# A change to a kernel

A Trainium2 kernel in raw Bass. Each change is traced through the code before it is run; then its result is given, and at the end why.

## The inputs

From the reference program:

~~~python
kernel_name = 'mk_adj_ffn_d1_adj_r2_bff4db'
_drawn_inputs = setup_inputs
def setup_inputs(seed: int=0):
    np.random.seed(seed)
    _w = jnp.asarray
    def _rec_inputs():
        import jax
        import jax.numpy as jnp
        _gk = jax.random.key(seed)
        x = -0.0002928 + 1 * jax.random.normal(jax.random.fold_in(_gk, 1), (64, 128, 128), jnp.float32)
        _w = (1.0 + jnp.arange(128, dtype=jnp.float32)) ** (-0.5)
        _w = _w / _w.mean()
        _pij = jnp.clip(0.03125 * _w[:, None] * _w[None, :], 0.0, 1.0)
        _a = jax.random.uniform(jax.random.fold_in(_gk, 2), (64, 128, 128)) < _pij
        adj = _a.astype(jnp.int32)
        return (x, adj)
    x, adj = _rec_inputs()
    def _L0_gnn_setup():
        import jax, jax.numpy as jnp
        import numpy as np
        ALPHA = 0.2
        NEG_BIG = -9000000000000000.0
        key = jax.random.key(seed)
        k1, k2, k3, k4 = jax.random.split(key, 4)
        B, N, Fin, Fout = (8, 1024, 128, 128)
        h = jax.random.normal(k1, (B, N, Fin), dtype=jnp.float32)
        adj = jax.random.randint(k2, (B, N, N), 0, 2, dtype=jnp.int32)
        gain = 1.414
        limW = gain * np.sqrt(6.0 / (Fin + Fout))
        W = jax.random.uniform(k3, (Fin, Fout), dtype=jnp.float32, minval=-limW, maxval=limW)
        lima = gain * np.sqrt(6.0 / (2 * Fout + 1))
        a = jax.random.uniform(k4, (2 * Fout, 1), dtype=jnp.float32, minval=-lima, maxval=lima)
        return {'h': h, 'adj': adj, 'W': W, 'a': a}
    _L0_gnn_all = _L0_gnn_setup()
    _L0_gnn_in = {k: v for k, v in _L0_gnn_all.items() if k in ('W', 'a')}
    del _L0_gnn_all
    def _L0_ffn_setup():
        import jax, jax.numpy as jnp
        import numpy as np
        D_MODEL = 128
        N_EXPERTS = 16
        HIDDEN = 256
        SCALE = 0.02
        key = jax.random.key(seed)
        ks = jax.random.split(key, 5)
        x = jax.random.normal(ks[0], (4, 4096, D_MODEL), dtype=jnp.float32)
        gate_w = jax.random.normal(ks[1], (D_MODEL, N_EXPERTS), dtype=jnp.float32) * SCALE
        gate_b = jnp.zeros((N_EXPERTS,), dtype=jnp.float32)
        w1 = jax.random.normal(ks[2], (N_EXPERTS, D_MODEL, HIDDEN), dtype=jnp.float32) * SCALE
        w2 = jax.random.normal(ks[3], (N_EXPERTS, D_MODEL, HIDDEN), dtype=jnp.float32) * SCALE
        w3 = jax.random.normal(ks[4], (N_EXPERTS, HIDDEN, D_MODEL), dtype=jnp.float32) * SCALE
        return {'x': x, 'gate_w': gate_w, 'gate_b': gate_b, 'w1': w1, 'w2': w2, 'w3': w3}
    _L0_ffn_all = _L0_ffn_setup()
    _L0_ffn_in = {k: v for k, v in _L0_ffn_all.items() if k in ('gate_w', 'gate_b', 'w1', 'w2', 'w3')}
    del _L0_ffn_all
    return {'x': x, 'adj': adj, 'L0_gnn_W': _L0_gnn_in['W'], 'L0_gnn_a': _L0_gnn_in['a'], 'L0_ffn_gate_w': _L0_ffn_in['gate_w'], 'L0_ffn_gate_b': _L0_ffn_in['gate_b'], 'L0_ffn_w1': _L0_ffn_in['w1'], 'L0_ffn_w2': _L0_ffn_in['w2'], 'L0_ffn_w3': _L0_ffn_in['w3']}
def setup_inputs(seed=0):
    import zlib
    import numpy as np
    out = dict(_drawn_inputs(seed))
    spreads = {'L0_ffn_gate_b': (0.0, 0.8)}
    factors = {'L0_ffn_gate_w': 8.0, 'L0_ffn_w1': 8.0, 'L0_ffn_w2': 8.0, 'L0_ffn_w3': 8.0}
    for name, (base, spread) in spreads.items():
        noise = np.random.default_rng([zlib.crc32(name.encode()), seed]).standard_normal(out[name].shape)
        drawn = base * np.exp(spread * noise) if base else spread * noise
        out[name] = jnp.asarray(drawn.astype(out[name].dtype))
    for name, factor in factors.items():
        out[name] = (out[name] * factor).astype(out[name].dtype)
    return out
~~~

## The kernel

This version passes the check below. Parts that the changes do not touch are left out, as marked.

~~~python
from contextlib import ExitStack
import concourse.bass as bass
from concourse import mybir
F32 = mybir.dt.float32
F32R = mybir.dt.float32r
F16 = mybir.dt.float16
BF16 = mybir.dt.bfloat16
I32 = mybir.dt.int32
U32 = mybir.dt.uint32
ALU = mybir.AluOpType
ACT = mybir.ActivationFunctionType
AX_X = mybir.AxisListType.X
P = 128
EPS = 1e-5
ALPHA = 0.2
NEG_BIG = -9000000000000000.0
def gnn_moe_kernel(nc, x, adj, gnn_w, gnn_a, gate_w, gate_b, w1, w2, w3, out):
    B, N, D = x.shape
    E, _, H = w1.shape
    assert N == P and D == P and H == 2 * P and E == 16
    Q = 4
    GROUPS = B // Q
    A = 4
    H_EARLY = 3
    PAYS = 4
    TOKENS = B * N
    K = 2
    REGION = TOKENS + P
    assert REGION % P == 0
    NOWHERE = K * TOKENS
    ROW = D + 4
    U = 28
    U_OWN = 16
    TILES = K * TOKENS // P + E - 1
    COUNT_BASE = REGION // P
    CHUNKS = 8
    C = B // CHUNKS
    PER_CHUNK = GROUPS // CHUNKS
    EARLY = 2
    SEGS = 2 + CHUNKS - 1 - EARLY
    EARLY_TILES = ((EARLY + 1) * C * P * K - E * (P - 1)) // P + 1
    HIDT_BY_ACT = 86
    RES = 3
    GATES_AT = 80
    RES_AT = (90, 90, 90, 106, 122, 138, TILES, TILES)
    ADD_AT = (86, 94, 102, 110, 118, 130, TILES + 3, TILES + 3)
    def last_tile_of(chunk):
        return -(-(chunk + 1) * C * P * K // P) + E - 2
    STORE_AT = tuple(a + C + 14 for a in ADD_AT)
    assert STORE_AT[CHUNKS - 4] < TILES <= STORE_AT[CHUNKS - 3] and RES_AT[CHUNKS - 3] < TILES == RES_AT[CHUNKS - 2]
    for c in range(CHUNKS):
        assert RES_AT[c] - U < ADD_AT[c]
        if c >= RES:
            assert ADD_AT[c - RES] + C <= ADD_AT[c]
    W3_BEHIND = 3
    R = 4
    rows_dram = nc.dram_tensor("dispatched_rows", [E * REGION + P, ROW], F32).ap()
    result_dram = nc.dram_tensor("expert_results", [K * TOKENS, D], F32).ap()
    ctx = ExitStack()
    with ctx:
        def sb(name, shape, dt):
            return ctx.enter_context(nc.sbuf_tensor(name, shape, dt))
        def sem(name):
            return ctx.enter_context(nc.semaphore(name))
        bank = [ctx.enter_context(nc.psum_tensor(f"bank{i}", [P, 512], F32)) for i in range(8)]
        hT_ps, z_ps, wh_ps, pT_ps, o_ps, h2T_ps, logit_ps, rank_ps = bank
        xT_ps, mlp_ps, gT_ps, y_ps = bank[0:2], bank[2:4], bank[4:6], bank[6:8]
        x_all = sb("x_all", [P, B * D], F32)
        W = 4 * H
        w12_split = sb("w12_split", [P, E * W], F32R)
# ... lines 71 to 73 left out
        before = sb("before", [P, P], F16)
        after = sb("after", [P, P], F16)
# ... lines 76 to 99 left out
        spare = sb("spare", [P, (U - U_OWN) * (ROW + D)], F32)
        h = spare[:, 0:Q * D]
        hT = spare[:, Q * D:Q * (D + N)]
        mask = spare[:, Q * (D + N):Q * (D + 2 * N)].bitcast(BF16).rearrange("p (s n) -> p s n", s=2)
        wh_at = (U - U_OWN) * ROW
        assert wh_at >= Q * (D + 2 * N) and wh_at + 2 * Q * D <= (U - U_OWN) * (ROW + D)
        wh = spare[:, wh_at:wh_at + 2 * Q * D].rearrange("p (s n) -> p s n", s=2)
        rows_spare = spare[:, 0:(U - U_OWN) * ROW].rearrange("p (u r) -> p u r", r=ROW)
        y_spare = spare[:, wh_at:(U - U_OWN) * (ROW + D)].rearrange("p (u r) -> p u r", r=D)
        work = sb("work", [P, 12 * Q * N], F32)
        assert 12 * Q * N == RES * K * C * D
        relu_z = work[:, 0 * Q * N:1 * Q * N]
        neg_e = work[:, 1 * Q * N:2 * Q * N]
        neg_max = sb("neg_max", [P, 2, Q], F32)
        prob = work[:, 2 * Q * N:3 * Q * N]
        row_sum = sb("row_sum", [P, 2, Q], F32)
        inv_sum = sb("inv_sum", [P, Q], F32)
        probT = work[:, 3 * Q * N:4 * Q * N]
        v1m = work[:, 4 * Q * N:5 * Q * N]
        exp_v = work[:, 5 * Q * N:6 * Q * N]
        pre = work[:, 6 * Q * N:7 * Q * N]
        pay = sb("pay", [P, PAYS, K, Q, ROW], F32)
        h2T = work[:, 7 * Q * N:8 * Q * N]
        adj_s = work[:, 8 * Q * N:12 * Q * N].bitcast(I32).rearrange("p (a n) -> p a n", a=A)
        top = sb("top", [P, Q, 8], F32)
        top_i = sb("top_i", [P, Q, 8], U32)
# ... lines 126 to 130 left out
        pos = sb("pos", [P, PAYS, K, Q], I32)
        gate = sb("gate", [P, K, B], F32)
        tanh_gap = sb("tanh_gap", [P, B], F32)
        end_i = sb("end_i", [P, E], I32)
        upto = sb("upto", [P, SEGS, E], F32)
        cnt_i = sb("cnt_i", [P, SEGS, E], I32)
        ntile_i = sb("ntile_i", [P, SEGS, E], I32)
        ntile = sb("ntile", [P, SEGS, E], F32)
        fresh = sb("fresh", [P, SEGS, E], F32)
        ones_e = sb("ones_e", [P, SEGS * E], F32)
        last_tile = sb("last_tile", [P, SEGS * E], F32)
        ahead = sb("ahead", [P, SEGS * E], F32)
        start_at = sb("start_at", [P, SEGS * E + 1], F32)
        jump = sb("jump", [P, SEGS * E], F32)
        passed = sb("passed", [P, 2, SEGS * E], F32)
        passed_jump = sb("passed_jump", [P, 2, SEGS * E], F32)
        n_passed = sb("n_passed", [P, 2], F32)
        jumped = sb("jumped", [P, 2], F32)
        n_passed_i = sb("n_passed_i", [P, 2], I32)
        row_f = sb("row_f", [P, 2], F32)
        table_e = sb("table_e", [P, 2], I32)
        table_r = sb("table_r", [P, 2], I32)
        full_i = sb("full_i", [P, E], I32)
        full = sb("full", [P, E], F32)
        full_end = sb("full_end", [P, E], F32)
        over = sb("over", [P, E], F32)
        over_full = sb("over_full", [P, E], F32)
        n_over = sb("n_over", [P, 1], F32)
# ... lines 159 to 168 left out
        y = sb("y", [P, U_OWN, D], F32)
        res = work[:, :].rearrange("p (s k n) -> p s k n", s=RES, k=K)
        x_in = [sem(f"x_in{i}") for i in range(A)]
        gnn_in = sem("gnn_in")
# ... lines 173 to 179 left out
        y_out = [sem(f"y_out{i}") for i in range(U)]
        res_in = [[sem(f"res_in{i}_{k}") for k in range(K)] for i in range(RES)]
        out_done = sem("out_done")
        pool_const = sem("pool_const")
        dve_const = sem("dve_const")
# ... lines 185 to 226 left out
        rank_of_done = sem("rank_of_done")
        rest_done = sem("rest_done")
        end_done = sem("end_done")
        tab_step = sem("tab_step")
# ... lines 231 to 240 left out
        hid_done = sem("hid_done")
        hidT_done = sem("hidT_done")
        hidT_copied = sem("hidT_copied")
        y_done = sem("y_done")
        y_copied = sem("y_copied")
        first_added = sem("first_added")
        sum_done = sem("sum_done")
        def wait(eng, s, value):
            if not isinstance(value, int) or value > 0:
                eng.wait_ge(s, value)
        def valid(n, end):
            return 0 <= n < end
        def iterations(body):
            for it in range(-2, GROUPS + 2):
                body(it, it % 2)
        def tiles(body, first):
            for n in range(first, TILES + W3_BEHIND):
                body(n)
        def rows_at(n, first, last):
            j = n % U
            return rows[:, j, first:last] if j < U_OWN else rows_spare[:, j - U_OWN, first:last]
        def y_at(n):
            j = n % U
            return y[:, j, :] if j < U_OWN else y_spare[:, j - U_OWN, :]
        def table_at(early, table, n):
            if n < EARLY_TILES:
                return early[n:n + 1, 0:1]
            return table[n % P:n % P + 1, n // P:n // P + 1]
        def slot_sent(g):
            return 16 * Q * (g // PAYS)
        def cols(t, g, n=Q * D):
            return t[:, bass.ds(g * n, n)]
        def fill_up(eng, first, end):
            ends = [eng.alloc_register(f"end{e}") for e in range(first, end)]
            eng.wait_ge(end_done, 1)
            eng.reg_load(ends, end_i[0:1, first:end])
            for reg in ends:
                row = eng.snap(reg, donate=True, min_val=0, max_val=E * REGION - P)
                eng.dma_start(rows_dram[bass.ds(row, P), :], zero_rows[:, :]).then_inc(filled, 16)
        block = ctx.enter_context(nc.Block())
        @block.sync
        def _(sp):
            x_v = x.rearrange("b n f -> n b f")
            adj_v = adj.rearrange("b n m -> n b m")
            def load_x(g):
                sp.dma_start(x_all[:, g * Q * D:(g + 1) * Q * D].rearrange("p (q f) -> p q f", q=Q),
                             x_v[:, g * Q:(g + 1) * Q, :]).then_inc(x_in[g % A], 16)
            def load_adj(g):
                wait(sp, mask_done, g - A + 1)
                sp.dma_start(adj_s[:, g % A, :].rearrange("p (q m) -> p q m", q=Q),
                             adj_v[:, g * Q:(g + 1) * Q, :]).then_inc(adj_in[g % A], 16)
            def load_weights(e):
                for k, w in enumerate((w1, w2)):
                    sp.dma_start(w12_split[:, e * W + (2 + k) * H:e * W + (3 + k) * H].bitcast(F32),
                                 w[e, :, :]).then_inc(w12_in[e % (E // 2)], 16)
                sp.dma_start(w3s[:, e * (2 * D):(e + 1) * (2 * D)].rearrange("p (c d) -> p c d", c=2),
                             w3[e, :, :].rearrange("(c p) d -> p c d", c=2)).then_inc(w3_in, 16)
            load_x(0)
            sp.dma_start(gw[:, :], gnn_w).then_inc(gnn_in, 16)
            sp.dma_start(a_col[:, :], gnn_a.rearrange("(k f) o -> f (k o)", k=2),
                         allow_slow_non_contiguous=True).then_inc(gnn_in, 16)
            load_adj(0)
# ... lines 303 to 307 left out
            load_adj(3)
            sp.dma_start(gate_ws[:, :], gate_w).then_inc(gate_in, 16)
            for q in range(Q):
                sp.dma_start(bias_row[:, q, :], gate_b.rearrange("(a e) -> a e", a=1)).then_inc(gate_in, 16)
            assert E == GROUPS
            for g in range(A, GROUPS):
                load_adj(g)
                load_x(g)
                load_weights(g - A)
            for e in range(E - A, E):
                load_weights(e)
            sp.wait_ge(pool_const, 1)
            sp.wait_ge(dve_const, 1)
            sp.dma_start(rows_dram[E * REGION:E * REGION + P, :], zero_rows[:, :]).then_inc(filled, 16)
            def load_rows(n):
                trip, j = divmod(n, U)
                if n == EARLY_TILES:
                    sp.wait_ge(table_done, 1)
                first = sp.value_load(table_at(early_r, table_r, n), min_val=0, max_val=E * REGION)
                if n == 0:
                    wait_scattered((EARLY + 1) * PER_CHUNK)
                if n == EARLY_TILES:
                    sp.wait_ge(filled, 16 * (E + 1))
                    wait_scattered(GROUPS)
                wait(sp, y_out[j], trip * 16)
                sp.dma_start(rows_at(n, 0, ROW), rows_dram[bass.ds(first, P), :]).then_inc(rows_in[j], 16)
            def wait_scattered(groups):
                for slot in range(PAYS):
                    for k in range(K):
                        sp.wait_ge(scattered[slot][k], 16 * Q * ((groups - 1 - slot) // PAYS + 1))
            res_v = result_dram.rearrange("(k n b) d -> n k b d", k=K, n=N)
            def wait_results(last):
                for j in range(U):
                    wait(sp, y_out[j], ((last - j) // U + 1) * 16)
            def load_results(c):
                wait_results(min(last_tile_of(max(c, EARLY)), TILES - 1))
                wait(sp, sum_done, c - RES + 1)
                for k in range(K):
                    sp.dma_start(res[:, c % RES, k, :].rearrange("p (b d) -> p b d", b=C),
                                 res_v[:, k, c * C:(c + 1) * C, :]).then_inc(res_in[c % RES][k], 16)
            out_v = out.rearrange("b n f -> n b f")
            def store(c):
                sp.wait_ge(sum_done, c + 1)
                sp.dma_start(out_v[:, c * C:(c + 1) * C, :],
                             x_all[:, c * C * D:(c + 1) * C * D].rearrange("p (b f) -> p b f", b=C)).then_inc(out_done, 16)
            sp.wait_ge(early_done, 1)
            for n in range(TILES):
                if n == U_OWN:
                    sp.wait_ge(wh_done, GROUPS)
                load_rows(n)
                if n == U - 1:
                    fill_up(sp, 0, E // 2)
                    fill_up(sp, E // 2, E)
                for c in range(CHUNKS):
                    if RES_AT[c] == n:
                        load_results(c)
                    if STORE_AT[c] == n:
                        store(c)
            store(CHUNKS - 3)
            load_results(CHUNKS - 2)
            store(CHUNKS - 2)
            load_results(CHUNKS - 1)
            store(CHUNKS - 1)
            sp.wait_ge(out_done, 16 * CHUNKS)
        @block.gpsimd
        def _(pool):
            nc.gpsimd.memset(ident[:, :], 0.0)
            nc.gpsimd.memset(ones_h[:, :], 1.0)
            nc.gpsimd.memset(after[:, :], 1.0)
            nc.gpsimd.memset(before[:, :], 1.0).then_inc(pool_const, 1)
            pool.wait_ge(pool_const, 1)
            nc.gpsimd.affine_select(out=ident[:, :], in_=ident[:, :], compare_op=ALU.not_equal, fill=1.0,
                                    base=0, pattern=[[-1, P]], channel_multiplier=1)
            nc.gpsimd.affine_select(out=before[:, :], in_=before[:, :], compare_op=ALU.is_gt, fill=0.0,
# ... lines 382 to 391 left out
            def scatter(g, slot):
                wait(pool, pos_done, g + 1)
                wait(pool, pay1_done, g + 1)
                for k in range(K):
                    for q in range(Q):
                        nc.gpsimd.indirect_dma_start(
                            out=rows_dram, out_offset=bass.IndirectOffsetOnAxis(
                                ap=pos[:, slot, k, q:q + 1].bitcast(U32), axis=0),
                            in_=pay[:, slot, k, q, :], in_offset=None,
                        ).then_inc(scattered[slot][k], 16)
            for g in range(GROUPS):
                scatter(g, g % PAYS)
            for n in range(TILES):
                pool.wait_ge(y_copied, n + 1)
                nc.gpsimd.indirect_dma_start(
# ... lines 407 to 411 left out
        def _(pe):
# ... lines 413 to 421 left out
            def normalised_transposed(g):
                pe.wait_ge(pay0_done, g + 1)
                wait(pe, h2T_copied, g)
                for q in range(Q):
                    last = nc.tensor.transpose(h2T_ps[:, q * N:(q + 1) * N], pay[:, g % PAYS, 0, q, 0:D], ident[:, :])
                last.then_inc(h2T_done, 1)
            def logits(g):
                if g == 0:
                    pe.wait_ge(gate_in, 16 * (1 + Q))
                pe.wait_ge(h2T_copied, g + 1)
                wait(pe, top_i_done, g)
                nc.tensor.matmul(logit_ps[:, 0:Q * E], ones_row[:, :], bias_row[:, :, :], start=True, stop=False,
                                 skip_group_check=True)
                for q in range(Q):
                    last = nc.tensor.matmul(logit_ps[:, q * E:(q + 1) * E], h2T[:, q * N:(q + 1) * N],
                                            gate_ws[:, :], start=False, stop=(q == Q - 1), skip_group_check=True)
                last.then_inc(logit_done, 1)
            def ranks(g):
                if g == 0:
                    nc.tensor.matmul(rank_ps[:, 0:Q * E], ones_h[:, :],
                                     count[:, :].unsqueeze(1).to_broadcast([P, Q, E]),
                                     start=True, stop=False, skip_group_check=True)
                pe.wait_ge(chosen_done, g + 1)
                nc.tensor.matmul(rank_ps[:, 0:Q * E], before[:, :], chosen_h[:, g % 2, :, :], start=False, stop=False,
                                 skip_group_check=True)
                for r in range(1, Q):
                    last = nc.tensor.matmul(rank_ps[:, r * E:Q * E], ones_h[:, :], chosen_h[:, g % 2, 0:Q - r, :],
                                            start=False, stop=(r == Q - 1), skip_group_check=True)
                last.then_inc(rank_done, 1)
            def rest_of_group(g):
                pe.wait_ge(rank_of_done, g + 1)
                last = nc.tensor.matmul(rank_ps[:, 0:Q * E], after[:, :], chosen_h[:, g % 2, :, :], start=False, stop=False,
                                        skip_group_check=True)
                for r in range(1, Q):
                    last = nc.tensor.matmul(rank_ps[:, 0:(Q - r) * E], ones_h[:, :], chosen_h[:, g % 2, r:Q, :],
                                            start=False, stop=(r == Q - 1), skip_group_check=True)
                last.then_inc(rest_done, 1)
            expert_reg = [pe.alloc_register(f"expert{j}") for j in range(16)]
            def load_expert(n):
                if n == EARLY_TILES:
                    pe.wait_ge(table_done, 1)
                pe.reg_load(expert_reg[n % 16], table_at(early_e, table_e, n))
            def expert(n):
                return pe.snap(expert_reg[n % 16], min_val=0, max_val=E - 1)
            def third_layer(n):
                w = w3s[:, bass.ds(expert(n) * (2 * D), 2 * D)]
                pe.wait_ge(hidT_copied, n + 1)
                if n == 0:
                    pe.wait_ge(top_i_done, GROUPS)
                if n == 1:
                    pe.wait_ge(end_done, 1)
                wait(pe, y_copied, n - 1)
                for c in range(2):
                    last = nc.tensor.matmul(y_ps[n % 2][:, 0:D], hidT[:, n % R, c * P:(c + 1) * P],
                                            w[:, c * D:(c + 1) * D], start=(c == 0), stop=(c == 1))
                last.then_inc(y_done, 1)
            def tile(step):
                n = step + 2
                if valid(n, TILES):
                    pe.wait_ge(rows_in[n % U], n // U * 16 + 16)
                    nc.tensor.transpose(xT_ps[n % 2][:, 0:P], rows_at(n, 0, D), ident[:, :]).then_inc(xT_done, 1)
                n = step - W3_BEHIND
                if 2 <= n < TILES:
                    third_layer(n)
                n = step - 1
                if valid(n, TILES):
                    pe.wait_ge(hid_done, n + 1)
                    if n == 1:
                        pe.wait_ge(h2T_copied, GROUPS)
                    for c in range(2):
                        last = nc.tensor.transpose(gT_ps[n % 2][:, c * P:(c + 1) * P],
                                                   hid[:, n % 2, c * P:(c + 1) * P], ident[:, :])
                    last.then_inc(hidT_done, 1)
                n = step + 1
                if valid(n, TILES):
                    w = w12_split[:, bass.ds(expert(n) * W, W)]
                    pe.wait_ge(xT_lo_done, n + 1)
                    for k, (rows_part, w_part) in enumerate(((xT_hi, 0), (xT_lo, 0), (xT_hi, 2 * H))):
                        last = nc.tensor.matmul(mlp_ps[n % 2][:, :], rows_part[:, n % 2, :], w[:, w_part:w_part + 2 * H],
                                                start=(k == 0), stop=(k == 2))
                    last.then_inc(mlp_done, 1)
                n = step + 2
                if valid(n, TILES) and n > 0:
                    load_expert(n)
# ... lines 506 to 586 left out
        def _(act):
# ... lines 588 to 592 left out
            def copy_transposed(g):
                act.wait_ge(h2T_done, g + 1)
                wait(act, logit_done, g)
                nc.scalar.activation(h2T[:, :], h2T_ps[:, :], ACT.Copy).then_inc(h2T_copied, 1)
            def tile(step):
                n = step
                if valid(n, TILES):
                    act.wait_ge(mlp_done, n + 1)
                    wait(act, hid_done, n - 1)
                    nc.scalar.activation(silu[:, n % 2, :], mlp_ps[n % 2][:, 0:H], ACT.Silu).then_inc(silu_done, 1)
                n = step + 2
                if valid(n, TILES):
                    act.wait_ge(xT_done, n + 1)
                    wait(act, mlp_done, n - 1)
                    nc.scalar.activation(xT_hi[:, n % 2, :], xT_ps[n % 2][:, 0:P], ACT.Copy).then_inc(xT_hi_done, 1)
                n = step - W3_BEHIND
                if valid(n, TILES):
                    act.wait_ge(y_done, n + 1)
                    wait(act, y_out[n % U], n // U * 16)
                    nc.scalar.activation(y_at(n), y_ps[n % 2][:, 0:D], ACT.Copy).then_inc(y_copied, 1)
                n = step - 1
                if HIDT_BY_ACT <= n < TILES:
                    if n == HIDT_BY_ACT:
                        act.wait_ge(hidT_copied, n)
                    act.wait_ge(hidT_done, n + 1)
                    wait(act, y_done, n - R + 1)
                    nc.scalar.activation(hidT[:, n % R, :], gT_ps[n % 2][:, 0:H], ACT.Copy).then_inc(hidT_copied, 1)
                if step == GATES_AT:
                    act.wait_ge(gap_done, GROUPS)
                    nc.scalar.activation(tanh_gap[:, :], gap[:, :], ACT.Tanh, scale=0.5).then_inc(gap_tanh, 1)
            def body(it, s):
# ... lines 624 to 686 left out
                if valid(g, GROUPS):
                    act.wait_ge(rstd_done, g + 5)
                    wait(act, scattered[g % PAYS][0], slot_sent(g))
                    for q in range(Q):
                        last = nc.scalar.activation(pay[:, g % PAYS, 0, q, 0:D], x_all[:, bass.ds(g * (Q * D) + q * D, D)],
                                                    ACT.Identity, bias=shift[:, q:q + 1], scale=rstd[:, q:q + 1])
                    last.then_inc(pay0_done, 1)
# ... lines 694 to 698 left out
        def _(dve):
# ... lines 700 to 702 left out
            nc.vector.memset(mv[:, :, :], 1.0)
            nc.vector.memset(pay[:, :, :, :, D + 1:ROW], 0.0)
            nc.vector.memset(zero_rows[:, 0:D], 0.0)
            nc.vector.memset(zero_rows[:, D:ROW].bitcast(I32), NOWHERE).then_inc(dve_const, 1)
            dve.wait_ge(pool_const, 2)
            nc.vector.tensor_copy(ident_b[:, :], ident[:, :])
            nc.vector.tensor_scalar(region_no[:, :], expert_no[:, :], float(REGION), None, ALU.mult)
            dve.wait_ge(gnn_in, 32)
            for k in range(2):
                last = nc.vector.tensor_copy(a_rep[:, k, :], a_col[:, k:k + 1].to_broadcast([P, P]))
            last.then_inc(a_spread, 1)
            def keep_count(c):
                dve.wait_ge(rest_done, (c + 1) * PER_CHUNK)
                if c == EARLY:
                    nc.vector.tensor_copy(upto[:, 0, :], rank_ps[:, 0:E])
                return nc.vector.tensor_copy(upto[:, 1 + c - EARLY, :], rank_ps[:, 0:E])
            def second_copy(g):
                dve.wait_ge(pay0_done, g + 1)
                wait(dve, scattered[g % PAYS][1], slot_sent(g))
                nc.vector.tensor_copy(pay[:, g % PAYS, 1, :, 0:D], pay[:, g % PAYS, 0, :, 0:D])
                nc.vector.tensor_copy(pay[:, g % PAYS, :, :, D].bitcast(I32), dest_all[:, :, bass.ds(g * Q, Q)])\
                    .then_inc(pay1_done, 1)
            def positions(g):
                dve.wait_ge(rank_done, g + 1)
                nc.vector.tensor_tensor(
                    rank_of[:, :, :, :],
                    rank_ps[:, 0:Q * E].rearrange("p (q e) -> p q e", q=Q).unsqueeze(1).to_broadcast([P, K, Q, E]),
                    chosen[:, :, :, :], ALU.mult).then_inc(rank_of_done, 1)
                dve.wait_ge(rank_of_done, g + 1)
                nc.vector.tensor_reduce(pos[:, g % PAYS, :, :], rank_of[:, :, :, :], AX_X, ALU.max).then_inc(pos_done, 1)
            def choices(g):
                dve.wait_ge(logit_done, g + 1)
                for q in range(Q):
                    last = nc.vector.max(top[:, q, :], logit_ps[:, q * E:(q + 1) * E])
                last.then_inc(top_done, 1)
                dve.wait_ge(top_done, g + 1)
                for q in range(Q):
                    last = nc.vector.max_index(top_i[:, q, :], top[:, q, :], logit_ps[:, q * E:(q + 1) * E])
                last.then_inc(top_i_done, 1)
                nc.vector.tensor_tensor(gap[:, g * Q:(g + 1) * Q], top[:, :, 1], top[:, :, 0], ALU.subtract)\
                    .then_inc(gap_done, 1)
                dve.wait_ge(top_i_done, g + 1)
                nc.vector.tensor_tensor(
                    chosen[:, :, :, :],
                    expert_no[:, :].unsqueeze(1).unsqueeze(1).to_broadcast([P, K, Q, E]),
                    top_i[:, :, 0:K].rearrange("p q k -> p k q").unsqueeze(3).to_broadcast([P, K, Q, E]),
                    ALU.is_equal).then_inc(each_chosen, 1)
                dve.wait_ge(each_chosen, g + 1)
                wait(dve, rank_done, g)
                nc.vector.tensor_tensor(chosen_h[:, g % 2, :, :], chosen[:, 0, :, :], chosen[:, 1, :, :], ALU.add)\
                    .then_inc(chosen_done, 1)
            def full_tiles():
                nc.vector.tensor_tensor(full_i[:, :], upto[:, 0, :], region_no[:, :], ALU.subtract).then_inc(early_step, 1)
                dve.wait_ge(early_step, 1)
                nc.vector.tensor_scalar(full_i[:, :], full_i[:, :], 7, None, ALU.arith_shift_right).then_inc(early_step, 1)
                dve.wait_ge(early_step, 2)
                nc.vector.tensor_copy(full[:, :], full_i[:, :]).then_inc(early_step, 1)
            def ends_of_full():
                dve.wait_ge(early_step, 3)
                nc.vector.tensor_tensor_scan(full_end[:, :], ones_e[:, 0:E], full[:, :], 0.0, ALU.mult, ALU.add)\
                    .then_inc(early_step, 1)
                dve.wait_ge(early_step, 4)
                nc.vector.tensor_tensor(over[:, :], tile_no[:, 0:1].to_broadcast([P, E]), full_end[:, :], ALU.is_ge)\
                    .then_inc(early_step, 1)
            def experts_over():
                dve.wait_ge(early_step, 5)
                nc.vector.tensor_tensor(over_full[:, :], over[:, :], full[:, :], ALU.mult)
                nc.vector.tensor_reduce(n_over[:, :], over[:, :], AX_X, ALU.add).then_inc(early_step, 1)
                dve.wait_ge(early_step, 6)
                nc.vector.tensor_reduce(n_skip[:, :], over_full[:, :], AX_X, ALU.add)
                nc.vector.tensor_scalar(over_row[:, :], n_over[:, :], float(REGION), None, ALU.mult)
                nc.vector.tensor_copy(early_e[:, :], n_over[:, :]).then_inc(early_step, 1)
            def early_rows():
                dve.wait_ge(early_step, 7)
                nc.vector.tensor_tensor(n_skip[:, :], tile_no[:, 0:1], n_skip[:, :], ALU.subtract).then_inc(early_step, 1)
                dve.wait_ge(early_step, 8)
                nc.vector.scalar_tensor_tensor(early_r[:, :], n_skip[:, :], float(P), over_row[:, :], ALU.mult, ALU.add)\
                    .then_inc(early_done, 1)
            def gates():
                dve.wait_ge(gap_tanh, 1)
                nc.vector.tensor_scalar(gate[:, 0, :], tanh_gap[:, :], -0.5, 0.5, ALU.mult, ALU.add)
                nc.vector.tensor_scalar(gate[:, 1, :], tanh_gap[:, :], 0.5, 0.5, ALU.mult, ALU.add).then_inc(gate_done, 1)
            def add_result(c, i):
                k, b = divmod(i, C)
                if b == 0:
                    dve.wait_ge(res_in[c % RES][k], c // RES * 16 + 16)
                    if k == 1:
                        dve.wait_ge(first_added, c + 1)
                xb = x_all[:, (c * C + b) * D:(c * C + b + 1) * D]
                added = nc.vector.scalar_tensor_tensor(xb, res[:, c % RES, k, b * D:(b + 1) * D],
                                                       gate[:, k, c * C + b:c * C + b + 1], xb, ALU.mult, ALU.add)
                if b == C - 1:
                    added.then_inc(first_added if k == 0 else sum_done, 1)
            def tile(step):
                n = step
                if valid(n, TILES):
                    dve.wait_ge(silu_done, n + 1)
                    wait(dve, hidT_done, n - 1)
                    nc.vector.tensor_tensor(hid[:, n % 2, :], silu[:, n % 2, :], mlp_ps[n % 2][:, H:2 * H], ALU.mult)\
                        .then_inc(hid_done, 1)
                n = step - 1
                if valid(n, HIDT_BY_ACT):
                    dve.wait_ge(hidT_done, n + 1)
                    wait(dve, y_done, n - R + 1)
                    nc.vector.tensor_copy(hidT[:, n % R, :], gT_ps[n % 2][:, 0:H]).then_inc(hidT_copied, 1)
                n = step + 2
                if valid(n, TILES):
                    dve.wait_ge(xT_hi_done, n + 1)
                    nc.vector.tensor_tensor(xT_lo[:, n % 2, :], xT_ps[n % 2][:, 0:P], xT_hi[:, n % 2, :].bitcast(F32),
                                            ALU.subtract).then_inc(xT_lo_done, 1)
                if step == GATES_AT + 2:
                    gates()
                if step == ADD_AT[0]:
                    dve.wait_ge(gate_done, 1)
                for c in range(CHUNKS):
                    if ADD_AT[c] <= step < ADD_AT[c] + C:
                        for i in range(K):
                            add_result(c, (step - ADD_AT[c]) * K + i)
            def body(it, s):
                early = it == GROUPS - 1
# ... lines 823 to 825 left out
                if valid(g, GROUPS):
                    xg = cols(x_all, g)
                    dve.wait_ge(prob_done, g + 1)
                    nc.vector.reciprocal(inv_sum[:, :], row_sum[:, s, :]).then_inc(inv_done, 1)
# ... lines 830 to 832 left out
                    nc.vector.tensor_tensor(v1m[:, :].rearrange("p (q d) -> p q d", q=Q),
                                            o_ps[:, :].rearrange("p (q d) -> p q d", q=Q),
                                            inv_sum[:, :].unsqueeze(2).to_broadcast([P, Q, D]),
                                            ALU.mult).then_inc(v_done, 1)
                m = it + 1
                if valid(m, GROUPS):
                    dve.wait_ge(adj_in[m % A], m // A * 16 + 16)
                    wait(dve, z_done, m - 1)
                    nc.vector.tensor_scalar(mask[:, 1 - s, :], adj_s[:, m % A, :], 0, NEG_BIG, ALU.is_le, ALU.mult)\
                        .then_inc(mask_done, 1)
                    if m < H_EARLY:
                        dve.wait_ge(rstd_done, m + 1)
                        wait(dve, hT_done, m)
                    for q in range(Q if m < H_EARLY else 0):
                        last = nc.vector.tensor_scalar(h[:, q * D:(q + 1) * D],
                                                       x_all[:, m * (Q * D) + q * D:m * (Q * D) + (q + 1) * D],
                                                       rstd[:, Q + q:Q + q + 1], shift[:, Q + q:Q + q + 1],
                                                       ALU.mult, ALU.add)
                    if m < H_EARLY:
                        last.then_inc(h_done, 1)
                if early:
                    full_tiles()
                if valid(g, GROUPS):
                    dve.wait_ge(v_done, g + 1)
                    nc.vector.scalar_tensor_tensor(pre[:, :], v1m[:, :], -1.0, xg, ALU.max, ALU.add).then_inc(pre_done, 1)
                g = it - 3
                if valid(g, GROUPS):
                    second_copy(g)
                g = it - 2
                if valid(g, GROUPS):
                    dve.wait_ge(exp_done, g + 1)
                    dve.wait_ge(pre_done, g + 1)
                    nc.vector.scalar_tensor_tensor(xg, exp_v[:, :], 1.0, pre[:, :], ALU.min, ALU.add)\
                        .then_inc(x2_done, 1)
                if early:
# ... lines 868 to 871 left out
                if valid(n, GROUPS):
                    dve.wait_ge(x_in[n % A], n // A * 16 + 16)
                    wait(dve, stats_done, n)
                    for q in range(Q):
                        last = nc.vector.bn_stats(x_stats[:, q, :], x_all[:, bass.ds(n * (Q * D) + q * D, D)])
                    last.then_inc(x_stats_done, 1)
                if valid(g, GROUPS):
                    wait(dve, x2_done, g + 1)
                    for q in range(Q):
                        last = nc.vector.bn_stats(x2_stats[:, q, :], x_all[:, bass.ds(g * (Q * D) + q * D, D)])
                    last.then_inc(x2_stats_done, 1)
                if last_turn:
# ... lines 884 to 894 left out
                    for q in range(Q):
                        last = nc.vector.bn_aggr(mv[:, q, :], x2_stats[:, q, :])
                    last.then_inc(stats_done, 1)
                if early:
                    experts_over()
                    early_rows()
                g = it - 3
                if valid(g, GROUPS):
                    dve.wait_ge(logit_done, g + 1)
                    for q in range(Q):
                        last = nc.vector.max(top[:, q, :], logit_ps[:, q * E:(q + 1) * E])
                    last.then_inc(top_done, 1)
                    if g % PER_CHUNK == 0 and g // PER_CHUNK > EARLY:
                        keep_count(g // PER_CHUNK - 1)
                    wait(dve, top_done, g + 1)
                    for q in range(Q):
                        last = nc.vector.max_index(top_i[:, q, :], top[:, q, :], logit_ps[:, q * E:(q + 1) * E])
                    last.then_inc(top_i_done, 1)
                if newton:
                    dve.wait_ge(rs_done, it + 3)
                    nc.vector.scalar_tensor_tensor(rs1[:, :], mv[:, :, 1], EPS, rs0[:, :], ALU.add, ALU.mult)\
                        .then_inc(newton_step, 1)
                if valid(g, GROUPS):
                    dve.wait_ge(top_i_done, g + 1)
                    nc.vector.tensor_tensor(
                        chosen[:, :, :, :],
# ... lines 921 to 923 left out
                if newton:
                    dve.wait_ge(newton_step, 3 * (it + 2) + 1)
                    nc.vector.scalar_tensor_tensor(rs2[:, :], rs1[:, :], -0.5, rs0[:, :], ALU.mult, ALU.mult)\
                        .then_inc(newton_step, 1)
                if valid(g, GROUPS):
                    nc.vector.tensor_tensor(gap[:, bass.ds(g * Q, Q)], top[:, :, 1], top[:, :, 0], ALU.subtract)\
                        .then_inc(gap_done, 1)
                if newton:
                    dve.wait_ge(newton_step, 3 * (it + 2) + 2)
                    wait(dve, pay0_done, it - 2)
                    if valid(it + 1, GROUPS):
                        wait(dve, h_done, it + 2)
                    nc.vector.scalar_tensor_tensor(rstd[:, :], rs2[:, :], 1.5, rs0[:, :], ALU.add, ALU.mult)\
                        .then_inc(newton_step, 1)
                if valid(g, GROUPS):
                    dve.wait_ge(each_chosen, g + 1)
                    wait(dve, rank_done, g)
                    nc.vector.tensor_tensor(chosen_h[:, g % 2, :, :], chosen[:, 0, :, :], chosen[:, 1, :, :], ALU.add)\
                        .then_inc(chosen_done, 1)
                if newton:
                    dve.wait_ge(newton_step, 3 * (it + 2) + 3)
                    nc.vector.scalar_tensor_tensor(shift[:, :], mv[:, :, 0], -1.0, rstd[:, :], ALU.mult, ALU.mult)\
                        .then_inc(rstd_done, 1)
                g = it
                if valid(g, GROUPS):
                    wait(dve, relu_done, g + 1)
                    wait(dve, prob_done, g)
                    for q in range(Q):
                        last = nc.vector.tensor_tensor_reduce(
                            neg_e[:, q * N:(q + 1) * N], z_ps[:, q * N:(q + 1) * N], relu_z[:, q * N:(q + 1) * N],
                            -ALPHA, 3.0e38, ALU.add, ALU.min, neg_max[:, s, q:q + 1])
                    last.then_inc(e_done, 1)
                e = it - 1
# ... lines 957 to 967 left out
            def counts_final():
                keep_count(CHUNKS - 1)
                nc.vector.tensor_copy(end_i[:, :], rank_ps[:, 0:E]).then_inc(end_done, 1)
            region_b = region_no[:, :].unsqueeze(1).to_broadcast([P, SEGS, E])
            def tile_counts():
                dve.wait_ge(end_done, 1)
                nc.vector.tensor_tensor(cnt_i[:, 0, :], upto[:, 0, :], region_no[:, :], ALU.subtract)
                nc.vector.scalar_tensor_tensor(cnt_i[:, 1:SEGS, :], upto[:, 1:SEGS, :], float(P - 1), region_b[:, 1:SEGS, :],
                                               ALU.add, ALU.subtract).then_inc(tab_step, 1)
                dve.wait_ge(tab_step, 1)
                nc.vector.tensor_scalar(ntile_i[:, :, :], cnt_i[:, :, :], 7, None, ALU.arith_shift_right).then_inc(tab_step, 1)
            def tile_segments():
                dve.wait_ge(tab_step, 2)
                nc.vector.tensor_copy(ntile[:, :, :], ntile_i[:, :, :]).then_inc(tab_step, 1)
                dve.wait_ge(tab_step, 3)
                nc.vector.tensor_copy(fresh[:, 0, :], ntile[:, 0, :])
                nc.vector.tensor_tensor(fresh[:, 1:SEGS, :], ntile[:, 1:SEGS, :], ntile[:, 0:SEGS - 1, :],
                                        ALU.subtract).then_inc(tab_step, 1)
            def segment_ends():
                dve.wait_ge(tab_step, 4)
                nc.vector.tensor_tensor_scan(last_tile[:, :], ones_e[:, :], fresh[:, :, :].rearrange("p c e -> p (c e)"), 0.0,
                                             ALU.mult, ALU.add).then_inc(tab_step, 1)
            def segments_passed():
                dve.wait_ge(tab_step, 5)
                nc.vector.tensor_tensor(passed[:, :, :], tile_no[:, :].unsqueeze(2).to_broadcast([P, 2, SEGS * E]),
                                        last_tile[:, :].unsqueeze(1).to_broadcast([P, 2, SEGS * E]), ALU.is_ge)
                nc.vector.tensor_tensor(ahead[:, :], ntile[:, :, :].rearrange("p c e -> p (c e)"), last_tile[:, :],
                                        ALU.subtract).then_inc(tab_step, 1)
            def segment_starts():
                dve.wait_ge(tab_step, 6)
                nc.vector.tensor_scalar(start_at[:, SEGS * E:SEGS * E + 1], last_tile[:, SEGS * E - 1:SEGS * E],
                                        -float(P), float(E * REGION), ALU.mult, ALU.add)
                nc.vector.scalar_tensor_tensor(start_at[:, 0:SEGS * E].rearrange("p (c e) -> p c e", c=SEGS),
                                               ahead[:, :].rearrange("p (c e) -> p c e", c=SEGS), float(P), region_b,
                                               ALU.mult, ALU.add).then_inc(tab_step, 1)
            def experts_of_tiles():
                nc.vector.tensor_reduce(n_passed[:, :], passed[:, :, :], AX_X, ALU.add)
                dve.wait_ge(tab_step, 7)
                nc.vector.tensor_tensor(jump[:, :], start_at[:, 1:SEGS * E + 1], start_at[:, 0:SEGS * E], ALU.subtract)\
                    .then_inc(tab_step, 1)
            def jumps_passed():
                dve.wait_ge(tab_step, 8)
                nc.vector.tensor_copy(n_passed_i[:, :], n_passed[:, :])
                nc.vector.tensor_tensor(passed_jump[:, :, :], passed[:, :, :],
                                        jump[:, :].unsqueeze(1).to_broadcast([P, 2, SEGS * E]), ALU.mult).then_inc(tab_step, 1)
            def jump_sums():
                dve.wait_ge(tab_step, 9)
                nc.vector.tensor_scalar(table_e[:, :], n_passed_i[:, :], E - 1, None, ALU.bitwise_and)
                nc.vector.tensor_reduce(jumped[:, :], passed_jump[:, :, :], AX_X, ALU.add).then_inc(tab_step, 1)
            def rows_of_tiles():
                dve.wait_ge(tab_step, 10)
                nc.vector.scalar_tensor_tensor(row_f[:, :], tile_no[:, :], float(P), jumped[:, :], ALU.mult, ALU.add)\
                    .then_inc(tab_step, 1)
                dve.wait_ge(tab_step, 11)
                nc.vector.tensor_scalar(table_r[:, :], row_f[:, :], float(E * REGION), None, ALU.min).then_inc(table_done, 1)
# ... lines 1023 to 1039 left out
            segment_starts()
            tile(10)
            experts_of_tiles()
            tile(11)
            jumps_passed()
            tile(12)
            jump_sums()
            tile(13)
            rows_of_tiles()
            tiles(tile, 14)
            for c in range(CHUNKS):
                if ADD_AT[c] >= TILES + W3_BEHIND:
                    for i in range(K * C):
                        add_result(c, i)
_INS = ["x", "adj", "L0_gnn_W", "L0_gnn_a", "L0_ffn_gate_w", "L0_ffn_gate_b", "L0_ffn_w1", "L0_ffn_w2", "L0_ffn_w3"]
def kernel(**inputs):
    import numpy as np
    import concourse.bacc as bacc
    from concourse.bass_utils import run_bass_kernel_spmd
    nc = bacc.Bacc("TRN2", target_bir_lowering=False, num_devices=1)
    arrays, args = {}, []
    for name in _INS:
        a = np.ascontiguousarray(inputs[name])
        arrays[f"in_{name}"] = a
        args.append(nc.dram_tensor(f"in_{name}", a.shape, mybir.dt.from_np(a.dtype), kind="ExternalInput").ap())
    x = arrays["in_x"]
    args.append(nc.dram_tensor("out", x.shape, mybir.dt.from_np(x.dtype), kind="ExternalOutput").ap())
    gnn_moe_kernel(nc, *args)
    r = run_bass_kernel_spmd(nc, [arrays], core_ids=[0])
    return r.results[0]["out"]
~~~

## The check

Each version is built for the chip and then run in the instruction-level simulator with its race detector on. The run must end, and the outputs must be finite and agree with the reference within bounds. A version can fail by a data race, a semaphore race, a deadlock, NaN or inf, wrong values, a read of memory that it has not written, or a refusal by the build. The simulator fills memory that was never written with NaN and refuses most reads of bytes that still belong to an earlier tile. The race detector takes semaphore waits and drains, with what follows from them, as order. Queue order serves between TensorE's matmuls and transposes, except in the row-tile case below; on another engine it does not order a compute instruction's write after an earlier compute instruction's read, whatever the distance. It also counts as data races, when nothing orders them, two engines on one PSUM bank and 32-partition quadrant, reads included; two matmuls from different row tiles of one tiling mode into one bank and quadrant; and two Pool instructions in which different Q7 cores both read or both write the same 16 partitions, the cores being counted from each operand's start partition. A wait on an engine's compute instruction covers its earlier compute instructions. Most reads of SBUF or PSUM bytes last written under another tensor's name are refused, padding included.

## Change 1, to the kernel above

~~~diff
--- before.py
+++ after.py
@@ -33,21 +33,24 @@
     U_OWN = 16
     TILES = K * TOKENS // P + E - 1
     COUNT_BASE = REGION // P
-    CHUNKS = 8
-    C = B // CHUNKS
-    PER_CHUNK = GROUPS // CHUNKS
+    ENDS = (8, 16, 24, 32, 40, 48, 56, 60, 64)
+    CHUNKS = len(ENDS)
+    STARTS = (0,) + ENDS[:-1]
+    C = 8
+    assert all(e % Q == 0 and e - b <= C for b, e in zip(STARTS, ENDS))
     EARLY = 2
     SEGS = 2 + CHUNKS - 1 - EARLY
-    EARLY_TILES = ((EARLY + 1) * C * P * K - E * (P - 1)) // P + 1
+    EARLY_GROUPS = ENDS[EARLY] // Q
+    EARLY_TILES = (ENDS[EARLY] * P * K - E * (P - 1)) // P + 1
     HIDT_BY_ACT = 86
     RES = 3
     GATES_AT = 80
-    RES_AT = (90, 90, 90, 106, 122, 138, TILES, TILES)
-    ADD_AT = (86, 94, 102, 110, 118, 130, TILES + 3, TILES + 3)
+    RES_AT = (90, 90, 90, 106, 122, 138, TILES, TILES, TILES)
+    ADD_AT = (92, 100, 108, 116, 124, 134, TILES + 3, TILES + 3, TILES + 3)
     def last_tile_of(chunk):
-        return -(-(chunk + 1) * C * P * K // P) + E - 2
-    STORE_AT = tuple(a + C + 14 for a in ADD_AT)
-    assert STORE_AT[CHUNKS - 4] < TILES <= STORE_AT[CHUNKS - 3] and RES_AT[CHUNKS - 3] < TILES == RES_AT[CHUNKS - 2]
+        return ENDS[chunk] * K + E - 2
+    STORE_AT = tuple(a + C + 10 for a in ADD_AT)
+    assert STORE_AT[4] < TILES <= STORE_AT[5] and RES_AT[5] < TILES == RES_AT[6]
     for c in range(CHUNKS):
         assert RES_AT[c] - U < ADD_AT[c]
         if c >= RES:
@@ -109,6 +112,9 @@
         work = sb("work", [P, 12 * Q * N], F32)
         assert 12 * Q * N == RES * K * C * D
         relu_z = work[:, 0 * Q * N:1 * Q * N]
+        assert 4 * SEGS * E <= Q * N
+        passed = work[:, 0:2 * SEGS * E].rearrange("p (a n) -> p a n", a=2)
+        passed_jump = work[:, 2 * SEGS * E:4 * SEGS * E].rearrange("p (a n) -> p a n", a=2)
         neg_e = work[:, 1 * Q * N:2 * Q * N]
         neg_max = sb("neg_max", [P, 2, Q], F32)
         prob = work[:, 2 * Q * N:3 * Q * N]
@@ -142,8 +148,6 @@
         ahead = sb("ahead", [P, SEGS * E], F32)
         start_at = sb("start_at", [P, SEGS * E + 1], F32)
         jump = sb("jump", [P, SEGS * E], F32)
-        passed = sb("passed", [P, 2, SEGS * E], F32)
-        passed_jump = sb("passed_jump", [P, 2, SEGS * E], F32)
         n_passed = sb("n_passed", [P, 2], F32)
         jumped = sb("jumped", [P, 2], F32)
         n_passed_i = sb("n_passed_i", [P, 2], I32)
@@ -250,6 +254,8 @@
                 eng.wait_ge(s, value)
         def valid(n, end):
             return 0 <= n < end
+        def blocks(c):
+            return ENDS[c] - STARTS[c]
         def iterations(body):
             for it in range(-2, GROUPS + 2):
                 body(it, it % 2)
@@ -325,7 +331,7 @@
                     sp.wait_ge(table_done, 1)
                 first = sp.value_load(table_at(early_r, table_r, n), min_val=0, max_val=E * REGION)
                 if n == 0:
-                    wait_scattered((EARLY + 1) * PER_CHUNK)
+                    wait_scattered(EARLY_GROUPS)
                 if n == EARLY_TILES:
                     sp.wait_ge(filled, 16 * (E + 1))
                     wait_scattered(GROUPS)
@@ -343,13 +349,13 @@
                 wait_results(min(last_tile_of(max(c, EARLY)), TILES - 1))
                 wait(sp, sum_done, c - RES + 1)
                 for k in range(K):
-                    sp.dma_start(res[:, c % RES, k, :].rearrange("p (b d) -> p b d", b=C),
-                                 res_v[:, k, c * C:(c + 1) * C, :]).then_inc(res_in[c % RES][k], 16)
+                    sp.dma_start(res[:, c % RES, k, 0:blocks(c) * D].rearrange("p (b d) -> p b d", b=blocks(c)),
+                                 res_v[:, k, STARTS[c]:ENDS[c], :]).then_inc(res_in[c % RES][k], 16)
             out_v = out.rearrange("b n f -> n b f")
             def store(c):
                 sp.wait_ge(sum_done, c + 1)
-                sp.dma_start(out_v[:, c * C:(c + 1) * C, :],
-                             x_all[:, c * C * D:(c + 1) * C * D].rearrange("p (b f) -> p b f", b=C)).then_inc(out_done, 16)
+                sp.dma_start(out_v[:, STARTS[c]:ENDS[c], :],
+                             x_all[:, STARTS[c] * D:ENDS[c] * D].rearrange("p (b f) -> p b f", b=blocks(c))).then_inc(out_done, 16)
             sp.wait_ge(early_done, 1)
             for n in range(TILES):
                 if n == U_OWN:
@@ -363,10 +369,9 @@
                         load_results(c)
                     if STORE_AT[c] == n:
                         store(c)
-            store(CHUNKS - 3)
-            load_results(CHUNKS - 2)
-            store(CHUNKS - 2)
-            load_results(CHUNKS - 1)
+            for c in range(6, CHUNKS):
+                load_results(c)
+                store(c - 1)
             store(CHUNKS - 1)
             sp.wait_ge(out_done, 16 * CHUNKS)
         @block.gpsimd
@@ -712,7 +717,7 @@
                 last = nc.vector.tensor_copy(a_rep[:, k, :], a_col[:, k:k + 1].to_broadcast([P, P]))
             last.then_inc(a_spread, 1)
             def keep_count(c):
-                dve.wait_ge(rest_done, (c + 1) * PER_CHUNK)
+                dve.wait_ge(rest_done, ENDS[c] // Q)
                 if c == EARLY:
                     nc.vector.tensor_copy(upto[:, 0, :], rank_ps[:, 0:E])
                 return nc.vector.tensor_copy(upto[:, 1 + c - EARLY, :], rank_ps[:, 0:E])
@@ -735,6 +740,7 @@
                 for q in range(Q):
                     last = nc.vector.max(top[:, q, :], logit_ps[:, q * E:(q + 1) * E])
                 last.then_inc(top_done, 1)
+                keep_count(CHUNKS - 2)
                 dve.wait_ge(top_done, g + 1)
                 for q in range(Q):
                     last = nc.vector.max_index(top_i[:, q, :], top[:, q, :], logit_ps[:, q * E:(q + 1) * E])
@@ -783,15 +789,16 @@
                 nc.vector.tensor_scalar(gate[:, 0, :], tanh_gap[:, :], -0.5, 0.5, ALU.mult, ALU.add)
                 nc.vector.tensor_scalar(gate[:, 1, :], tanh_gap[:, :], 0.5, 0.5, ALU.mult, ALU.add).then_inc(gate_done, 1)
             def add_result(c, i):
-                k, b = divmod(i, C)
+                k, b = divmod(i, blocks(c))
+                at = STARTS[c] + b
                 if b == 0:
                     dve.wait_ge(res_in[c % RES][k], c // RES * 16 + 16)
                     if k == 1:
                         dve.wait_ge(first_added, c + 1)
-                xb = x_all[:, (c * C + b) * D:(c * C + b + 1) * D]
+                xb = x_all[:, at * D:(at + 1) * D]
                 added = nc.vector.scalar_tensor_tensor(xb, res[:, c % RES, k, b * D:(b + 1) * D],
-                                                       gate[:, k, c * C + b:c * C + b + 1], xb, ALU.mult, ALU.add)
-                if b == C - 1:
+                                                       gate[:, k, at:at + 1], xb, ALU.mult, ALU.add)
+                if b == blocks(c) - 1:
                     added.then_inc(first_added if k == 0 else sum_done, 1)
             def tile(step):
                 n = step
@@ -904,8 +911,8 @@
                     for q in range(Q):
                         last = nc.vector.max(top[:, q, :], logit_ps[:, q * E:(q + 1) * E])
                     last.then_inc(top_done, 1)
-                    if g % PER_CHUNK == 0 and g // PER_CHUNK > EARLY:
-                        keep_count(g // PER_CHUNK - 1)
+                    if g * Q in ENDS[EARLY:]:
+                        keep_count(ENDS.index(g * Q))
                     wait(dve, top_done, g + 1)
                     for q in range(Q):
                         last = nc.vector.max_index(top_i[:, q, :], top[:, q, :], logit_ps[:, q * E:(q + 1) * E])
@@ -1049,7 +1056,7 @@
             tiles(tile, 14)
             for c in range(CHUNKS):
                 if ADD_AT[c] >= TILES + W3_BEHIND:
-                    for i in range(K * C):
+                    for i in range(K * blocks(c)):
                         add_result(c, i)
 _INS = ["x", "adj", "L0_gnn_W", "L0_gnn_a", "L0_ffn_gate_w", "L0_ffn_gate_b", "L0_ffn_w1", "L0_ffn_w2", "L0_ffn_w3"]
 def kernel(**inputs):
~~~

### Trace

1. Hunks in order.
   - Constants: ENDS gives 9 chunks. SEGS, EARLY_TILES, RES_AT, ADD_AT, STORE_AT and last_tile_of change, with new asserts.
   - `passed` and `passed_jump` move from their own SBUF tensors into `work[:, 0:512]`, the bytes of relu_z.
   - New helper `blocks(c)`.
   - load_rows: scattered wait by EARLY_GROUPS.
   - load_results and store: STARTS/ENDS slices of res, result_dram, x_all and out.
   - SP tail: loop over chunks 6..8.
   - keep_count: rest_done threshold. choices gains a `keep_count(CHUNKS - 2)`, which reads bank 7 (rank_ps).
   - add_result: divmod by blocks(c). The in-loop keep_count condition and the final add loop also change.

2. Constants. B=64, Q=4, GROUPS=16, TILES = 128+15 = 143, CHUNKS=9, SEGS = 2+9-1-2 = 8, SEGS*E = 128. EARLY_GROUPS = 6, and EARLY_TILES = (6144-2032)//128+1 = 33, as before. STORE_AT = 110, 118, 126, 134, 142, 152, 164, 164, 164. The assert reads 142 < 143 <= 152 and 138 < 143 == 143. RES_AT-28 lies below ADD_AT everywhere (110 < 134, 115 < 146). ADD_AT[c-3]+8 <= ADD_AT[c]: 100<=116, 108<=124, 116<=134, 124<=146, 132<=146, 142<=146. Block sizes are 8 seven times, then 4 and 4, all multiples of Q. `4 * SEGS * E` = 512 <= 512. All asserts hold.

3. Space. Ten SEGS-sized tensors grow by 16 words each, 640 bytes. Two tensors of 2*112*4 = 896 bytes each go, 1792 in all. The net is a shrink.

4. Do all rows of `upto` get written? In the loop g = it-3 reaches 14 at it=17. `g * Q in ENDS[EARLY:]` is true for g=6, 8, 10, 12, 14, giving keep_count(2..6) and rows 1..5, plus row 0 at c=2. Group 15 is not in the loop, so it belongs to choices(15), which calls keep_count(7) for row 6. counts_final calls keep_count(8) for row 7. tile_counts reads 0..7 after end_done, whose increment comes from a later DVE instruction. Nothing unwritten remains. The call of choices is in left-out lines, but the loop's end at g=14 leaves only g=15 for it.

5. Is the count in keep_count(7) right? It waits `rest_done` >= 60//4 = 15, so groups 0..14, 60 blocks, are in rank_ps. After rest_of_group every q column holds the running total, so columns 0:E are the right ones.

6. Can PE write bank 7 while that copy reads it? The next PE write there is ranks(15), behind `pe.wait_ge(chosen_done, g + 1)` = 16, which DVE increments after the copy in choices(15). third_layer(1) uses the bank after end_done. Bank and quadrant are ordered both ways.

7. Can the new rest_done wait deadlock? rest_of_group(14) needs rank_of_done 15, from positions(14). positions(14) reads `chosen`, which choices(15) overwrites, so it has to stand before choices(15) on DVE. On PE, rest_of_group(14) must stand before ranks(15), because the bank is a running sum. Ahead of rest_of_group(14) PE could get stuck on something DVE gives after this wait, such as top_i_done 16 (third_layer(0)) or an early xT_lo_done. The PE order around there is in left-out lines. The loop's g=14 case has the same pairing, rest_done 14 wanted between max and max_index, and is known to run there. The tail order stays the one residual risk.

8. `passed` over relu_z: is the DVE write after earlier accesses? relu_z is read by tensor_tensor_reduce on DVE (e_done) and written before relu_done. Same-engine order does not serve for a write after a read, so a wait is needed. DVE waits prob_done 16 for group 15 before its reciprocal. The probability needs neg_max from that same reduction, so ACT must have waited e_done 16 (its line is left out). relu_done 16 is waited by DVE too. segments_passed comes after the iterations, since it needs end_done.

9. Inside the table code: passed is written before tab_step 6. segment_starts waits 6, then experts_of_tiles reads it. passed_jump is written with tab_step 9, and jump_sums waits 9 before the read. The two views are 0:256 and 256:512, disjoint, and neg_e starts at 512. Both carry the tensor name `work`, so no foreign-name read arises.

10. Results land on the same bytes: res slot 0 is work[0:2048], written by the SP DMA at n=90. SP waited table_done at n=33, and table_done comes after jump_sums' reads. Covered.

11. Table arithmetic with 128 segments. start_at has 129 columns, the last from last_tile[127]. jump telescopes from start_at[0] = (ntile-last_tile)*128+0 = 0. Tiles past the end pass 128 segments, 128 & 15 = 0, a valid expert, and the row is clamped at E*REGION. Other segments give index mod 16 = expert. Values stay under 2^24.

12. last_tile_of: at most 2*ENDS+15 tiles cover a prefix, so the last index is 2*ENDS+14: 62, 78, 94, 110, 126, 134, 142 for chunks 2..8. For chunk 7 wait_results(134) asks slot 22 for ((112)//28+1)*16 = 80, five trips, tile 134 included. Blocks 56..59 are then complete, because segment row 6 ends at block 60. Tiles 135..142 hold only later blocks or padding rows.

13. SP against DVE. n=90: loads 0..2 wait for tiles up to 62; DVE consumes at 92, 100, 108. n=106: sum_done 1 from step 99, whose rows end at 101. n=122: sum_done 2 from step 107. n=138: sum_done 3 from step 115, tile 110; DVE wants it at 134, and rows through 137 are already issued. Stores: 110 wants step 99, 118 wants 107, 126 wants 115, 134 wants 123, 142 wants 131. None waits on a DVE step that needs rows not yet sent.

14. SP tail: load 6 (sum_done 4), store 5 (sum_done 6, steps 134..141), load 7 (5), store 6 (7), load 8 (6), store 7 (8), store 8 (9). DVE adds 6, 7, 8 after the tiles, each load issued ahead of the store that needs its sum. Slots 0, 1, 2 were last used by chunks 3, 4, 5. res_in reaches 48 for each, matching c//3*16+16. Nine stores give out_done 144 = 16*9.

15. add_result: chunks 0..5 inside tile() have 8 blocks, so 8 steps times 2 items is 16. Chunk 7 runs 8 items, k, b = divmod(i, 4), at = 56+b, with increments at b=3; chunk 8 has at = 60+b. first_added c+1 is waited before k=1. Gate columns match block numbers. The gate_done wait sits at step 92, after gates at 82.

16. No printed line still uses PER_CHUNK. Left-out lines cannot be checked for it.

17. Weighing: no fault is met in the printed lines. The riskiest new access is keep_count(7) reading bank 7 in choices(15), closed by rest_done 15 before and chosen_done 16 after. Its only open side is the hidden PE tail order, which could turn it into a hang. The reuse of relu_z is closed by prob_done 16 and table_done. A pass is expected.

Verdict before the run: it passes the check (chance of passing: 86 in 100).

### Result

The version passed the check. It also gave the right result on a Trainium2 chip.

## Why change 1 passed

A near version read memory that it had not written, or went out of bounds:

~~~text
RuntimeError: Attempt to read data for sbuf tensor upto (id: 54) accessed memory that's partially uninitialized
~~~

From that version to this one:

~~~diff
--- before.py
+++ after.py
@@ -741,4 +741,5 @@
                     last = nc.vector.max(top[:, q, :], logit_ps[:, q * E:(q + 1) * E])
                 last.then_inc(top_done, 1)
+                keep_count(CHUNKS - 2)
                 dve.wait_ge(top_done, g + 1)
                 for q in range(Q):
~~~

The place most easily broken is the boundary at 60 blocks. `iterations` runs to it = 17, so `g = it-3` ends at 14. The test `g * Q in ENDS[EARLY:]` is met only for g = 6, 8, 10, 12, 14, which fills `upto` rows 0 to 5. The boundary 60 = 15 * 4 belongs to group 15, which the printed loop never reaches, and `counts_final` writes only row 7. Row 6 is left to the added `keep_count(CHUNKS - 2)` in `choices`. It waits `rest_done` 60 // 4 = 15, so `rank_ps` holds groups 0 to 14, and `ranks(15)` cannot write the bank before `chosen_done` 16, which comes after the copy.

The near version lacks only that call. Its run stopped with "sbuf tensor upto ... partially uninitialized". The message does not name the reading instruction. It is likely the `scalar_tensor_tensor` in `tile_counts` that reads `upto[:, 1:SEGS, :]`, with row 6 unwritten. The deciding rule is the check's: memory that was never written must as a rule not be read. The loop bounds in the code show which row that is.

The trace in hindsight. The forecast was right. Step 4 decided it: it counted the rows that the loop writes, found row 6 missing, and gave it to the new call. Steps 5 and 6 confirmed the count and the bank order. Step 4 inferred the `choices(15)` call, which stands in left-out lines. Step 7 left the PE order around `rest_of_group(14)` open, and step 8 inferred from left-out ACT lines that `prob_done` follows `e_done`. The pass settles the hang doubt of step 7 and shows no race for step 8 under the detector.

To carry over. When chunk boundaries become uneven, list which loop trip or tail call writes each row of the per-boundary table. A pipelined loop that stops one group early leaves any boundary on the last group to the tail code.
